# A change to a kernel

A Trainium2 kernel in Tile for eight cores. Each change is traced through the code before it is run; then its result is given, and at the end why.

## The inputs

From the reference program:

~~~python
kernel_name = 'mk_decoder_preln_d1_seqx_r8_2e1750'
~~~

The reference program's inputs, by name, type and shape, before any split over the cores:

~~~text
x: bfloat16 [16, 128, 256]
ctx_512: bfloat16 [16, 128, 64]
L0_attn_Wq: bfloat16 [256, 256]
L0_attn_Wk: bfloat16 [256, 64]
L0_attn_Wv: bfloat16 [256, 64]
L0_attn_Wo: bfloat16 [256, 256]
L0_attn_bo: bfloat16 [256]
L0_xattn_q_norm_w: bfloat16 [256]
L0_xattn_k_norm_w: bfloat16 [64]
L0_xattn_w_out: bfloat16 [256, 256]
L0_ffn_router_w: bfloat16 [256, 8]
L0_ffn_w1: bfloat16 [8, 256, 1024]
L0_ffn_w2: bfloat16 [8, 512, 256]
L0_ffn_w_gate: bfloat16 [256, 1024]
L0_ffn_w_up: bfloat16 [256, 1024]
L0_ffn_w_down: bfloat16 [1024, 256]
~~~

## The kernel

This version passes the check below.

~~~python
import numpy as np
import ml_dtypes
import concourse.bass as bass
import concourse.tile as tile
from concourse import mybir
F32 = mybir.dt.float32
BF16 = mybir.dt.bfloat16
F16 = mybir.dt.float16
U32 = mybir.dt.uint32
ACTF = mybir.ActivationFunctionType
ALU = mybir.AluOpType
EPS = 1e-5
GRP = [list(range(8))]
def input_shard_spec():
    ax = ("core_a", "core_b", "hbm")
    return {"x": (ax, None, None), "ctx_512": (ax, None, None)}
def _rope_tables():
    inv = (1.0 / np.float32(10000.0) ** (np.arange(0, 16, 2, dtype=np.float32) / np.float32(16))).astype(np.float32)
    fr = np.outer(np.arange(128, dtype=np.float32), inv).astype(np.float32)
    emb = np.concatenate([fr, fr], -1)
    return np.cos(emb).astype(np.float32), np.sin(emb).astype(np.float32)
def kernel(tc: tile.TileContext, ins: dict, outs: list) -> None:
    nc = tc.nc
    bf = ml_dtypes.bfloat16
    cos, sin = _rope_tables()
    k_i = np.arange(128)[:, None]
    q_i = np.arange(128)[None, :]
    mask = np.where(k_i <= q_i, 0.0, -1e30).astype(np.float32)
    c_bf = np.concatenate([np.eye(128, dtype=np.float32), np.tile(mask, (1, 4))], 1).astype(bf)
    c_f = np.concatenate([cos, sin, np.tile(np.arange(8, dtype=np.float32)[None], (128, 1))], 1).astype(np.float32)
    cbf_d = nc.inline_tensor(c_bf, name="cbf")
    c16_d = nc.inline_tensor(np.eye(128, dtype=np.float16), name="c16")
    cf_d = nc.inline_tensor(c_f, name="cf")
    out = outs[0]
    with (
        tc.sbuf_pool(name="w", bufs=1) as wp,
        tc.sbuf_pool(name="s", bufs=4) as sp,
        tc.sbuf_pool(name="a", bufs=2) as ap,
        tc.psum_pool(name="pr", bufs=1) as ppr,
        tc.psum_pool(name="pb", bufs=6) as pb,
    ):
        x_sb = [wp.tile([128, 256], BF16, name=f"x_sb{b}") for b in range(2)]
        nc.sync.dma_start(out=x_sb[0][:], in_=ins["x"][0, :, :])
        ident16 = wp.tile([128, 128], F16, name="ident16")
        nc.scalar.dma_start(out=ident16[:], in_=c16_d[:, :])
        nc.sync.dma_start(out=x_sb[1][:], in_=ins["x"][1, :, :])
        wq0 = wp.tile([128, 2, 256], BF16, name="wq0")
        wk0 = wp.tile([128, 2, 64], BF16, name="wk0")
        wv = wp.tile([128, 2, 64], BF16, name="wv")
        nc.scalar.dma_start(out=wq0[:], in_=ins["L0_attn_Wq"].rearrange("(c p) n -> p c n", p=128))
        nc.sync.dma_start(out=wk0[:], in_=ins["L0_attn_Wk"].rearrange("(c p) n -> p c n", p=128))
        cbf = wp.tile([128, 640], BF16, name="cbf_sb")
        nc.scalar.dma_start(out=cbf[:], in_=cbf_d[:, :])
        nc.sync.dma_start(out=wv[:], in_=ins["L0_attn_Wv"].rearrange("(c p) n -> p c n", p=128))
        bo = wp.tile([1, 256], BF16, name="bo")
        nc.scalar.dma_start(out=bo[:], in_=ins["L0_attn_bo"][:].unsqueeze(0))
        ctx = wp.tile([128, 2, 64], BF16, name="ctx")
        nc.gpsimd.dma_start(out=ctx[:], in_=ins["ctx_512"].rearrange("b t c -> t b c"))
        cf = wp.tile([128, 40], F32, name="cf_sb")
        nc.gpsimd.dma_start(out=cf[:], in_=cf_d[:, :])
        qw = wp.tile([128, 256], BF16, name="qw")
        kw = wp.tile([128, 64], BF16, name="kw")
        nc.gpsimd.dma_start(out=kw[:], in_=ins["L0_xattn_k_norm_w"][:].partition_broadcast(128))
        nc.gpsimd.dma_start(out=qw[:], in_=ins["L0_xattn_q_norm_w"][:].partition_broadcast(128))
        wo = wp.tile([128, 2, 256], BF16, name="wo")
        nc.sync.dma_start(out=wo[:], in_=ins["L0_attn_Wo"].rearrange("(c p) n -> p c n", p=128))
        wx = wp.tile([128, 2, 256], BF16, name="wx")
        nc.sync.dma_start(out=wx[:], in_=ins["L0_xattn_w_out"].rearrange("(c p) n -> p c n", p=128))
        rw = wp.tile([128, 2, 8], BF16, name="rw")
        nc.sync.dma_start(out=rw[:], in_=ins["L0_ffn_router_w"].rearrange("(c p) n -> p c n", p=128))
        wg = wp.tile([128, 2, 1024], BF16, name="wg")
        wu = wp.tile([128, 2, 1024], BF16, name="wu")
        wd = wp.tile([128, 8, 256], BF16, name="wd")
        nc.sync.dma_start(out=wg[:], in_=ins["L0_ffn_w_gate"].rearrange("(c p) n -> p c n", p=128))
        nc.sync.dma_start(out=wu[:], in_=ins["L0_ffn_w_up"].rearrange("(c p) n -> p c n", p=128))
        nc.sync.dma_start(out=wd[:], in_=ins["L0_ffn_w_down"].rearrange("(c p) n -> p c n", p=128))
        w1 = []
        w2 = []
        for e in range(8):
            t1 = wp.tile([128, 2, 1024], BF16, name=f"w1_{e}")
            t2 = wp.tile([128, 4, 256], BF16, name=f"w2_{e}")
            nc.sync.dma_start(out=t1[:], in_=ins["L0_ffn_w1"][e, :, :].rearrange("(c p) n -> p c n", p=128))
            nc.sync.dma_start(out=t2[:], in_=ins["L0_ffn_w2"][e, :, :].rearrange("(c p) n -> p c n", p=128))
            w1.append(t1)
            w2.append(t2)
        ident = cbf[:, 0:128]
        maskb = cbf[:, 128:640]
        cos_t = cf[:, 0:16]
        sin_t = cf[:, 16:32]
        iota8 = cf[:, 32:40]
        mhalf = wp.tile([128, 1], F32, name="mhalf")
        nc.gpsimd.memset(mhalf[:], -0.5)
        ones1 = wp.tile([1, 128], BF16, name="ones1")
        nc.gpsimd.memset(ones1[:], 1.0)
        wq = wp.tile([128, 2, 4, 4, 32], BF16, name="wq")
        wk = wp.tile([128, 2, 4, 32], BF16, name="wk")
        nc.vector.memset(wq[:], 0.0)
        nc.vector.memset(wk[:], 0.0)
        va = []
        vx = []
        for b in range(2):
            t = wp.tile([128, 4, 17], F16, name=f"va{b}")
            nc.gpsimd.memset(t[:, :, 16:17], 1.0)
            va.append(t)
            t = wp.tile([128, 4, 17], BF16, name=f"vx{b}")
            nc.gpsimd.memset(t[:, :, 16:17], 1.0)
            vx.append(t)
        nc.vector.tensor_copy(
            wk[:, :, :, 0:16].rearrange("p c g d -> p (c g) d"), wk0[:].rearrange("p c (g d) -> p (c g) d", g=4)
        )
        for kc in range(2):
            nc.scalar.copy(wq[:, kc, :, :, 0:16], wq0[:, kc, :].rearrange("p (g s d) -> p s g d", g=4, s=4))
        res = [ppr.tile([128, 256], F32, name=f"res{b}") for b in range(2)]
        cs = wp.tile([128, 4, 4, 2, 16], F16, name="cs")
        wxT = wp.tile([128, 2, 256], BF16, name="wxT")
        kxT = [wp.tile([128, 128], F16, name=f"kxT{b}") for b in range(2)]
        def layernorm(src, dst, c_eps):
            st = sp.tile([128, 6], F32, name="st")
            mv = sp.tile([128, 2], F32, name="mv")
            rs = sp.tile([128, 1], F32, name="rs")
            nc.vector.bn_stats(st[:], src)
            nc.vector.bn_aggr(mv[:], st[:])
            nc.gpsimd.tensor_scalar(rs[:], mv[:, 1:2], c_eps, None, op0=ALU.add)
            nc.gpsimd.tensor_tensor(rs[:], rs[:], mhalf[:], op=ALU.pow)
            nc.vector.tensor_scalar(dst, src, mv[:, 0:1], rs[:], op0=ALU.subtract, op1=ALU.mult)
        def setup_k():
            ksq = wp.tile([128, 2, 64], F32, name="ksq")
            kss = wp.tile([128, 2], F32, name="kss")
            krs = wp.tile([128, 2], F32, name="krs")
            for b in range(2):
                nc.vector.scalar_tensor_tensor(
                    ksq[:, b, :],
                    ctx[:, b, :],
                    1.0 / 64,
                    ctx[:, b, :],
                    op0=ALU.mult,
                    op1=ALU.mult,
                    accum_out=kss[:, b : b + 1],
                )
            nc.gpsimd.tensor_scalar(kss[:], kss[:], EPS, None, op0=ALU.add)
            nc.gpsimd.tensor_tensor(krs[:], kss[:], mhalf[:].to_broadcast([128, 2]), op=ALU.pow)
            for b in range(2):
                t = wp.tile([128, 64], F32, name=f"kkw{b}")
                nc.gpsimd.tensor_scalar(t[:], ctx[:, b, :], krs[:, b : b + 1], None, op0=ALU.mult)
                nc.gpsimd.tensor_tensor(t[:], t[:], kw[:], op=ALU.mult)
                c = wp.tile([128, 4, 16], F32, name=f"kc{b}")
                s = wp.tile([128, 4, 16], F32, name=f"ks{b}")
                tv = t[:].rearrange("p (g d) -> p g d", g=4)
                nc.gpsimd.tensor_tensor(c[:], tv, cos_t.unsqueeze(1).to_broadcast([128, 4, 16]), op=ALU.mult)
                nc.gpsimd.tensor_tensor(s[:], tv, sin_t.unsqueeze(1).to_broadcast([128, 4, 16]), op=ALU.mult)
                kx = wp.tile([128, 4, 32], F16, name=f"kx{b}")
                nc.gpsimd.tensor_tensor(kx[:, :, 0:8], c[:, :, 0:8], s[:, :, 8:16], op=ALU.subtract)
                nc.gpsimd.tensor_tensor(kx[:, :, 8:16], c[:, :, 8:16], s[:, :, 0:8], op=ALU.add)
                nc.gpsimd.tensor_copy(kx[:, :, 16:24], kx[:, :, 8:16])
                nc.gpsimd.tensor_tensor(kx[:, :, 24:32], s[:, :, 8:16], c[:, :, 0:8], op=ALU.subtract)
                nc.gpsimd.tensor_copy(vx[b][:, :, 0:16], ctx[:, b, :].rearrange("p (g d) -> p g d", g=4))
                tp = pb.tile([128, 128], F16, name="tp", tag="b")
                nc.tensor.transpose(tp[:], kx[:].rearrange("p g d -> p (g d)"), ident16[:])
                nc.vector.tensor_copy(kxT[b][:], tp[:])
            qw_v = qw[:].rearrange("p (g s d) -> p s g d", g=4, s=4)
            for j, tab in enumerate((cos_t, sin_t)):
                nc.gpsimd.tensor_tensor(
                    cs[:, :, :, j, :], qw_v, tab.unsqueeze(1).unsqueeze(1).to_broadcast([128, 4, 4, 16]), op=ALU.mult
                )
            tp = pb.tile([128, 2, 256], BF16, name="tp", tag="b")
            for kc in range(2):
                for oc in range(2):
                    nc.tensor.transpose(
                        tp[:, kc, oc * 128 : (oc + 1) * 128], wx[:, oc, kc * 128 : (kc + 1) * 128], ident
                    )
            nc.scalar.copy(wxT[:], tp[:])
        def attend(qT, kT, kp, v, scale, wmat, b):
            P = ap.tile([128, 4, 512], F16, name="P")
            scs = []
            for g in range(4):
                sc = pb.tile([128, 512], F32, name="sc", tag="b")
                nc.tensor.matmul(sc[:], ident, maskb, start=True, stop=False)
                scs.append(sc)
                if g % 2 == 1:
                    for j in (g - 1, g):
                        nc.tensor.matmul(
                            scs[j][:],
                            kT[32 * j : 32 * j + kp, :],
                            qT[32 * j : 32 * j + kp, :, :].rearrange("p s q -> p (s q)"),
                            start=False,
                            stop=True,
                            tile_position=(32 * j, 0),
                        )
                        nc.scalar.activation(P[:, j, :], scs[j][:], ACTF.Exp, scale=scale)
                    yield
            o = pb.tile([128, 16, 17], F32, name="o", tag="b")
            rd = ap.tile([128, 16], F32, name="rd")
            cx = ap.tile([128, 16, 16], F16, name="cx")
            for h in range(16):
                g, s = h // 4, h % 4
                nc.tensor.matmul(o[:, h, :], P[:, g, s * 128 : (s + 1) * 128], v[:, g, :], start=True, stop=True)
            nc.vector.reciprocal(rd[:], o[:, :, 16])
            nc.vector.tensor_tensor(cx[:], o[:, :, 0:16], rd[:].unsqueeze(2).to_broadcast([128, 16, 16]), op=ALU.mult)
            tp = pb.tile([128, 2, 128], F16, name="tp", tag="b")
            for kc in range(2):
                nc.tensor.transpose(
                    tp[:, kc, :], cx[:, kc * 8 : kc * 8 + 8, :].rearrange("p h d -> p (h d)"), ident16[:]
                )
            cxT = ap.tile([128, 2, 128], F16, name="cxT")
            nc.vector.tensor_copy(cxT[:], tp[:])
            for kc in range(2):
                nc.tensor.matmul(res[b][:], cxT[:, kc, :], wmat[:, kc, :], start=False, stop=False, skip_group_check=True)
            yield
        xT3 = [wp.tile([128, 2, 128], F16, name=f"xT3_{b}") for b in range(2)]
        G = [wp.tile([128, 8], F32, name=f"G{b}") for b in range(2)]
        def attention(b):
            xn = ap.tile([128, 256], F16, name="xn")
            layernorm(x_sb[b][:], xn[:], EPS)
            tp = pb.tile([128, 2, 128], F16, name="tp", tag="b")
            for kc in range(2):
                nc.tensor.transpose(tp[:, kc, :], xn[:, kc * 128 : (kc + 1) * 128], ident16[:])
            xnT = ap.tile([128, 2, 128], F16, name="xnT")
            nc.vector.tensor_copy(xnT[:], tp[:])
            yield
            kv = pb.tile([128, 192], F32, name="kv", tag="b")
            for kc in range(2):
                nc.tensor.matmul(
                    kv[:, 0:128],
                    wk[:, kc, :, :].rearrange("p g d -> p (g d)"),
                    xnT[:, kc, :],
                    start=(kc == 0),
                    stop=(kc == 1),
                )
            kT = ap.tile([128, 128], F16, name="kT")
            nc.vector.tensor_copy(kT[:], kv[:, 0:128])
            qp = pb.tile([128, 4, 128], F32, name="qp", tag="b")
            for s in range(4):
                for kc in range(2):
                    nc.tensor.matmul(
                        qp[:, s, :],
                        wq[:, kc, s, :, :].rearrange("p g d -> p (g d)"),
                        xnT[:, kc, :],
                        start=(kc == 0),
                        stop=(kc == 1),
                    )
            qT = ap.tile([128, 4, 128], F16, name="qT")
            nc.scalar.copy(qT[:], qp[:])
            vp = pb.tile([128, 64], F32, name="vp", tag="b")
            for kc in range(2):
                nc.tensor.matmul(vp[:], xnT[:, kc, :], wv[:, kc, :], start=(kc == 0), stop=(kc == 1))
            nc.vector.tensor_copy(va[b][:, :, 0:16], vp[:].rearrange("p (g d) -> p g d", g=4))
            nc.tensor.matmul(res[b][:], ident, x_sb[b][:], start=True, stop=False, skip_group_check=True)
            nc.tensor.matmul(res[b][:], ones1[:], bo[:], start=False, stop=False, skip_group_check=True)
            yield
            yield from attend(qT, kT, 16, va[b], 0.25, wo, b)
            c2 = EPS * EPS / (1 + EPS)
            xn = ap.tile([128, 256], F16, name="xn")
            layernorm(res[b][:], xn[:], c2)
            ab = ap.tile([128, 4, 4, 2, 16], F16, name="ab")
            xv = xn[:].rearrange("p (g s d) -> p s g d", g=4, s=4)
            for j in range(2):
                nc.vector.tensor_tensor(ab[:, :, :, j, :], xv, cs[:, :, :, j, :], op=ALU.mult)
            yield
            tp = pb.tile([128, 4, 128], F16, name="tp", tag="b")
            for s in range(4):
                nc.tensor.transpose(tp[:, s, :], ab[:, s, :, :, :].rearrange("p g j d -> p (g j d)"), ident16[:])
            qT = ap.tile([128, 4, 128], F16, name="qT")
            nc.vector.tensor_copy(qT[:], tp[:])
            yield
            yield from attend(qT, kxT[b], 32, vx[b], 0.25 * (1 + EPS) ** -0.5, wxT, b)
            xn = ap.tile([128, 256], F16, name="xn")
            layernorm(res[b][:], xn[:], EPS)
            tp = pb.tile([128, 2, 128], F16, name="tp", tag="b")
            for kc in range(2):
                nc.tensor.transpose(tp[:, kc, :], xn[:, kc * 128 : (kc + 1) * 128], ident16[:])
            nc.vector.tensor_copy(xT3[b][:], tp[:])
            yield
        def route(b):
            lp = pb.tile([128, 8], F32, name="lp", tag="b")
            for kc in range(2):
                nc.tensor.matmul(lp[:], xT3[b][:, kc, :], rw[:, kc, :], start=(kc == 0), stop=(kc == 1))
            lg = sp.tile([128, 8], F32, name="lg")
            nc.vector.tensor_copy(lg[:], lp[:])
            m8 = sp.tile([128, 8], F32, name="m8")
            i8 = sp.tile([128, 8], U32, name="i8")
            nc.vector.max(m8[:], lg[:])
            nc.vector.max_index(i8[:], m8[:], lg[:])
            i8f = sp.tile([128, 2], F32, name="i8f")
            nc.gpsimd.tensor_copy(i8f[:], i8[:, 0:2])
            d = sp.tile([128, 1], F32, name="d")
            nc.gpsimd.tensor_sub(d[:], m8[:, 0:1], m8[:, 1:2])
            th = sp.tile([128, 1], F32, name="th")
            nc.scalar.activation(th[:], d[:], ACTF.Tanh, scale=0.5)
            s12 = sp.tile([128, 2], F32, name="s12")
            nc.gpsimd.tensor_scalar(s12[:, 0:1], th[:], 0.5, 0.5, op0=ALU.mult, op1=ALU.add)
            nc.gpsimd.tensor_scalar(s12[:, 1:2], th[:], -0.5, 0.5, op0=ALU.mult, op1=ALU.add)
            g1 = sp.tile([128, 8], F32, name="g1")
            g2 = sp.tile([128, 8], F32, name="g2")
            nc.gpsimd.tensor_scalar(g1[:], iota8, i8f[:, 0:1], s12[:, 0:1], op0=ALU.is_equal, op1=ALU.mult)
            nc.gpsimd.tensor_scalar(g2[:], iota8, i8f[:, 1:2], s12[:, 1:2], op0=ALU.is_equal, op1=ALU.mult)
            nc.gpsimd.tensor_add(G[b][:], g1[:], g2[:])
        def glu(fg, fu, b):
            gp = pb.tile([128, 4, 128], F32, name="gp", tag="b")
            up = pb.tile([128, 4, 128], F32, name="up", tag="b")
            for pt, fn in ((gp, fg), (up, fu)):
                for c in range(4):
                    for kc in range(2):
                        nc.tensor.matmul(pt[:, c, :], fn(c, kc), xT3[b][:, kc, :], start=(kc == 0), stop=(kc == 1))
            sg = ap.tile([128, 4, 128], BF16, name="sg")
            nc.scalar.activation(sg[:], gp[:], ACTF.Silu)
            hT = ap.tile([128, 4, 128], BF16, name="hT")
            nc.vector.tensor_tensor(hT[:], sg[:], up[:], op=ALU.mult)
            return hT
        mine = [wp.tile([128, 256], BF16, name=f"mine{b}") for b in range(2)]
        acc = [wp.tile([128, 256], F32, name=f"acc{b}") for b in range(2)]
        def moe(b):
            for half in range(2):
                o = half * 512
                hT = glu(
                    lambda c, kc: wg[:, kc, o + c * 128 : o + (c + 1) * 128],
                    lambda c, kc: wu[:, kc, o + c * 128 : o + (c + 1) * 128],
                    b,
                )
                for c in range(4):
                    nc.tensor.matmul(
                        res[b][:],
                        hT[:, c, :],
                        wd[:, half * 4 + c, :],
                        start=False,
                        stop=(half == 1 and c == 3),
                        skip_group_check=True,
                    )
                if half == 0:
                    route(b)
            nc.scalar.copy(acc[b][:], res[b][:])
            for e in range(8):
                hT = glu(
                    lambda c, kc: w1[e][:, kc, c * 128 : (c + 1) * 128],
                    lambda c, kc: w1[e][:, kc, 512 + c * 128 : 512 + (c + 1) * 128],
                    b,
                )
                y = pb.tile([128, 256], F32, name="y", tag="b")
                for c in range(4):
                    nc.tensor.matmul(y[:], hT[:, c, :], w2[e][:, c, :], start=(c == 0), stop=(c == 3))
                dst = mine[b] if e == 7 else acc[b]
                nc.vector.scalar_tensor_tensor(
                    dst[:], y[:], G[b][:, e : e + 1], acc[b][:], op0=ALU.mult, op1=ALU.add
                )
        a0 = attention(0)
        a1 = attention(1)
        next(a0)
        next(a1)
        setup_k()
        done = False
        while True:
            r0 = next(a0, "end")
            r1 = next(a1, "end")
            if r0 == "end" and r1 == "end":
                break
        every = [wp.tile([128, 8, 256], BF16, name=f"every{b}") for b in range(2)]
        out_v = out.rearrange("(r b) t c -> b t r c", b=2)
        for b in range(2):
            moe(b)
            with tc.collective(replica_groups=GRP, shared_outs=[every[b][:]], sems=1) as cc:
                (recv,) = cc.sems
                inc = cc.remote_dma_broadcast_einops(
                    every[b][:], mine[b][:], remote_sem=recv, repeat="R p f -> S p R f"
                )
                cc.wait_inc(recv, inc, acquire=[every[b][:]])
            nc.sync.dma_start(out=out_v[b], in_=every[b][:])
~~~

## The check

Each version is built for the chip and then run in the instruction-level simulator with its race detector on. The run must end, and the outputs must be finite and agree with the reference within bounds. A version can fail by a data race, a semaphore race, a deadlock, NaN or inf, wrong values, a read of memory that it has not written, or a refusal by the build. The simulator fills memory that was never written with NaN and refuses most reads of bytes that still belong to an earlier tile. Tile gives a tile its slot at its first write; tiles of one tag take their slots in the order in which the code first writes them, while other ready work may be reordered; a deadlock over slots is found when the kernel is built.

## Change 1, to the kernel above

~~~diff
--- before.py
+++ after.py
@@ -40,81 +40,72 @@
         tc.psum_pool(name="pb", bufs=6) as pb,
     ):
         x_sb = [wp.tile([128, 256], BF16, name=f"x_sb{b}") for b in range(2)]
-        nc.sync.dma_start(out=x_sb[0][:], in_=ins["x"][0, :, :])
         ident16 = wp.tile([128, 128], F16, name="ident16")
-        nc.scalar.dma_start(out=ident16[:], in_=c16_d[:, :])
-        nc.sync.dma_start(out=x_sb[1][:], in_=ins["x"][1, :, :])
         wq0 = wp.tile([128, 2, 256], BF16, name="wq0")
         wk0 = wp.tile([128, 2, 64], BF16, name="wk0")
         wv = wp.tile([128, 2, 64], BF16, name="wv")
-        nc.scalar.dma_start(out=wq0[:], in_=ins["L0_attn_Wq"].rearrange("(c p) n -> p c n", p=128))
-        nc.sync.dma_start(out=wk0[:], in_=ins["L0_attn_Wk"].rearrange("(c p) n -> p c n", p=128))
         cbf = wp.tile([128, 640], BF16, name="cbf_sb")
-        nc.scalar.dma_start(out=cbf[:], in_=cbf_d[:, :])
-        nc.sync.dma_start(out=wv[:], in_=ins["L0_attn_Wv"].rearrange("(c p) n -> p c n", p=128))
         bo = wp.tile([1, 256], BF16, name="bo")
-        nc.scalar.dma_start(out=bo[:], in_=ins["L0_attn_bo"][:].unsqueeze(0))
         ctx = wp.tile([128, 2, 64], BF16, name="ctx")
-        nc.gpsimd.dma_start(out=ctx[:], in_=ins["ctx_512"].rearrange("b t c -> t b c"))
         cf = wp.tile([128, 40], F32, name="cf_sb")
-        nc.gpsimd.dma_start(out=cf[:], in_=cf_d[:, :])
         qw = wp.tile([128, 256], BF16, name="qw")
         kw = wp.tile([128, 64], BF16, name="kw")
-        nc.gpsimd.dma_start(out=kw[:], in_=ins["L0_xattn_k_norm_w"][:].partition_broadcast(128))
-        nc.gpsimd.dma_start(out=qw[:], in_=ins["L0_xattn_q_norm_w"][:].partition_broadcast(128))
         wo = wp.tile([128, 2, 256], BF16, name="wo")
-        nc.sync.dma_start(out=wo[:], in_=ins["L0_attn_Wo"].rearrange("(c p) n -> p c n", p=128))
         wx = wp.tile([128, 2, 256], BF16, name="wx")
-        nc.sync.dma_start(out=wx[:], in_=ins["L0_xattn_w_out"].rearrange("(c p) n -> p c n", p=128))
         rw = wp.tile([128, 2, 8], BF16, name="rw")
-        nc.sync.dma_start(out=rw[:], in_=ins["L0_ffn_router_w"].rearrange("(c p) n -> p c n", p=128))
         wg = wp.tile([128, 2, 1024], BF16, name="wg")
         wu = wp.tile([128, 2, 1024], BF16, name="wu")
         wd = wp.tile([128, 8, 256], BF16, name="wd")
-        nc.sync.dma_start(out=wg[:], in_=ins["L0_ffn_w_gate"].rearrange("(c p) n -> p c n", p=128))
-        nc.sync.dma_start(out=wu[:], in_=ins["L0_ffn_w_up"].rearrange("(c p) n -> p c n", p=128))
-        nc.sync.dma_start(out=wd[:], in_=ins["L0_ffn_w_down"].rearrange("(c p) n -> p c n", p=128))
-        w1 = []
-        w2 = []
+        w1 = [wp.tile([128, 2, 1024], BF16, name=f"w1_{e}") for e in range(8)]
+        w2 = [wp.tile([128, 4, 256], BF16, name=f"w2_{e}") for e in range(8)]
+        wq = wp.tile([128, 2, 4, 4, 32], BF16, name="wq")
+        wk = wp.tile([128, 2, 4, 32], BF16, name="wk")
+        mhalf = wp.tile([128, 1], F32, name="mhalf")
+        ones1 = wp.tile([1, 128], BF16, name="ones1")
+        va = [wp.tile([128, 4, 17], F16, name=f"va{b}") for b in range(2)]
+        vx = [wp.tile([128, 4, 17], BF16, name=f"vx{b}") for b in range(2)]
+        def rows(ap):
+            return ap.rearrange("(c p) n -> p c n", p=128)
+        nc.sync.dma_start(out=x_sb[0][:], in_=ins["x"][0, :, :])
+        nc.scalar.dma_start(out=cbf[:], in_=cbf_d[:, :])
+        nc.sync.dma_start(out=x_sb[1][:], in_=ins["x"][1, :, :])
+        nc.scalar.dma_start(out=ident16[:], in_=c16_d[:, :])
+        nc.sync.dma_start(out=wk0[:], in_=rows(ins["L0_attn_Wk"]))
+        nc.scalar.dma_start(out=wq0[:], in_=rows(ins["L0_attn_Wq"]))
+        nc.sync.dma_start(out=wv[:], in_=rows(ins["L0_attn_Wv"]))
+        nc.gpsimd.dma_start(out=ctx[:], in_=ins["ctx_512"].rearrange("b t c -> t b c"))
+        nc.gpsimd.dma_start(out=kw[:], in_=ins["L0_xattn_k_norm_w"][:].partition_broadcast(128))
+        nc.sync.dma_start(out=cf[:], in_=cf_d[:, :])
+        nc.sync.dma_start(out=qw[:], in_=ins["L0_xattn_q_norm_w"][:].partition_broadcast(128))
+        nc.sync.dma_start(out=bo[:], in_=ins["L0_attn_bo"][:].unsqueeze(0))
+        nc.sync.dma_start(out=wo[:], in_=rows(ins["L0_attn_Wo"]))
+        nc.sync.dma_start(out=wx[:], in_=rows(ins["L0_xattn_w_out"]))
+        nc.sync.dma_start(out=rw[:], in_=rows(ins["L0_ffn_router_w"]))
+        nc.sync.dma_start(out=wg[:], in_=rows(ins["L0_ffn_w_gate"]))
+        nc.sync.dma_start(out=wu[:], in_=rows(ins["L0_ffn_w_up"]))
+        nc.sync.dma_start(out=wd[:], in_=rows(ins["L0_ffn_w_down"]))
         for e in range(8):
-            t1 = wp.tile([128, 2, 1024], BF16, name=f"w1_{e}")
-            t2 = wp.tile([128, 4, 256], BF16, name=f"w2_{e}")
-            nc.sync.dma_start(out=t1[:], in_=ins["L0_ffn_w1"][e, :, :].rearrange("(c p) n -> p c n", p=128))
-            nc.sync.dma_start(out=t2[:], in_=ins["L0_ffn_w2"][e, :, :].rearrange("(c p) n -> p c n", p=128))
-            w1.append(t1)
-            w2.append(t2)
+            nc.sync.dma_start(out=w1[e][:], in_=rows(ins["L0_ffn_w1"][e, :, :]))
+            nc.sync.dma_start(out=w2[e][:], in_=rows(ins["L0_ffn_w2"][e, :, :]))
         ident = cbf[:, 0:128]
         maskb = cbf[:, 128:640]
         cos_t = cf[:, 0:16]
         sin_t = cf[:, 16:32]
         iota8 = cf[:, 32:40]
-        mhalf = wp.tile([128, 1], F32, name="mhalf")
+        nc.vector.memset(wk[:], 0.0)
+        nc.vector.memset(wq[:], 0.0)
         nc.gpsimd.memset(mhalf[:], -0.5)
-        ones1 = wp.tile([1, 128], BF16, name="ones1")
         nc.gpsimd.memset(ones1[:], 1.0)
-        wq = wp.tile([128, 2, 4, 4, 32], BF16, name="wq")
-        wk = wp.tile([128, 2, 4, 32], BF16, name="wk")
-        nc.vector.memset(wq[:], 0.0)
-        nc.vector.memset(wk[:], 0.0)
-        va = []
-        vx = []
         for b in range(2):
-            t = wp.tile([128, 4, 17], F16, name=f"va{b}")
-            nc.gpsimd.memset(t[:, :, 16:17], 1.0)
-            va.append(t)
-            t = wp.tile([128, 4, 17], BF16, name=f"vx{b}")
-            nc.gpsimd.memset(t[:, :, 16:17], 1.0)
-            vx.append(t)
-        nc.vector.tensor_copy(
-            wk[:, :, :, 0:16].rearrange("p c g d -> p (c g) d"), wk0[:].rearrange("p c (g d) -> p (c g) d", g=4)
-        )
-        for kc in range(2):
-            nc.scalar.copy(wq[:, kc, :, :, 0:16], wq0[:, kc, :].rearrange("p (g s d) -> p s g d", g=4, s=4))
+            nc.gpsimd.memset(va[b][:, :, 16:17], 1.0)
+            nc.gpsimd.memset(vx[b][:, :, 16:17], 1.0)
         res = [ppr.tile([128, 256], F32, name=f"res{b}") for b in range(2)]
         cs = wp.tile([128, 4, 4, 2, 16], F16, name="cs")
         wxT = wp.tile([128, 2, 256], BF16, name="wxT")
         kxT = [wp.tile([128, 128], F16, name=f"kxT{b}") for b in range(2)]
-        def layernorm(src, dst, c_eps):
+        ksc = wp.tile([128, 2], F32, name="ksc")
+        kx = wp.tile([128, 2, 4, 32], F16, name="kx")
+        def stats(src, c_eps):
             st = sp.tile([128, 6], F32, name="st")
             mv = sp.tile([128, 2], F32, name="mv")
             rs = sp.tile([128, 1], F32, name="rs")
@@ -122,11 +113,20 @@
             nc.vector.bn_aggr(mv[:], st[:])
             nc.gpsimd.tensor_scalar(rs[:], mv[:, 1:2], c_eps, None, op0=ALU.add)
             nc.gpsimd.tensor_tensor(rs[:], rs[:], mhalf[:], op=ALU.pow)
-            nc.vector.tensor_scalar(dst, src, mv[:, 0:1], rs[:], op0=ALU.subtract, op1=ALU.mult)
-        def setup_k():
+            return mv, rs
+        def normed(src, mv, rs):
+            xn = ap.tile([128, 256], F16, name="xn")
+            nc.vector.tensor_scalar(xn[:], src, mv[:, 0:1], rs[:], op0=ALU.subtract, op1=ALU.mult)
+            return xn
+        def pad_weights():
+            nc.vector.tensor_copy(
+                wk[:, :, :, 0:16].rearrange("p c g d -> p (c g) d"), wk0[:].rearrange("p c (g d) -> p (c g) d", g=4)
+            )
+            for kc in range(2):
+                nc.scalar.copy(wq[:, kc, :, :, 0:16], wq0[:, kc, :].rearrange("p (g s d) -> p s g d", g=4, s=4))
+        def setup_k_pool():
             ksq = wp.tile([128, 2, 64], F32, name="ksq")
             kss = wp.tile([128, 2], F32, name="kss")
-            krs = wp.tile([128, 2], F32, name="krs")
             for b in range(2):
                 nc.vector.scalar_tensor_tensor(
                     ksq[:, b, :],
@@ -137,57 +137,69 @@
                     op1=ALU.mult,
                     accum_out=kss[:, b : b + 1],
                 )
+            t = wp.tile([128, 2, 64], F32, name="kkw")
+            c = wp.tile([128, 8, 16], F32, name="kc")
+            s = wp.tile([128, 8, 16], F32, name="ks")
+            nc.gpsimd.tensor_tensor(t[:], ctx[:], kw[:].unsqueeze(1).to_broadcast([128, 2, 64]), op=ALU.mult)
+            tv = t[:].rearrange("p b (g d) -> p (b g) d", g=4)
+            nc.gpsimd.tensor_tensor(c[:], tv, cos_t.unsqueeze(1).to_broadcast([128, 8, 16]), op=ALU.mult)
+            nc.gpsimd.tensor_tensor(s[:], tv, sin_t.unsqueeze(1).to_broadcast([128, 8, 16]), op=ALU.mult)
+            kv = kx[:].rearrange("p b g d -> p (b g) d")
+            nc.gpsimd.tensor_tensor(kv[:, :, 0:8], c[:, :, 0:8], s[:, :, 8:16], op=ALU.subtract)
+            nc.gpsimd.tensor_tensor(kv[:, :, 8:16], c[:, :, 8:16], s[:, :, 0:8], op=ALU.add)
+            nc.gpsimd.tensor_tensor(kv[:, :, 16:24], c[:, :, 8:16], s[:, :, 0:8], op=ALU.add)
+            nc.gpsimd.tensor_tensor(kv[:, :, 24:32], s[:, :, 8:16], c[:, :, 0:8], op=ALU.subtract)
             nc.gpsimd.tensor_scalar(kss[:], kss[:], EPS, None, op0=ALU.add)
-            nc.gpsimd.tensor_tensor(krs[:], kss[:], mhalf[:].to_broadcast([128, 2]), op=ALU.pow)
+            nc.gpsimd.tensor_tensor(ksc[:], kss[:], mhalf[:].to_broadcast([128, 2]), op=ALU.pow)
+            nc.gpsimd.tensor_scalar(ksc[:], ksc[:], 0.25 * (1 + EPS) ** -0.5, None, op0=ALU.mult)
             for b in range(2):
-                t = wp.tile([128, 64], F32, name=f"kkw{b}")
-                nc.gpsimd.tensor_scalar(t[:], ctx[:, b, :], krs[:, b : b + 1], None, op0=ALU.mult)
-                nc.gpsimd.tensor_tensor(t[:], t[:], kw[:], op=ALU.mult)
-                c = wp.tile([128, 4, 16], F32, name=f"kc{b}")
-                s = wp.tile([128, 4, 16], F32, name=f"ks{b}")
-                tv = t[:].rearrange("p (g d) -> p g d", g=4)
-                nc.gpsimd.tensor_tensor(c[:], tv, cos_t.unsqueeze(1).to_broadcast([128, 4, 16]), op=ALU.mult)
-                nc.gpsimd.tensor_tensor(s[:], tv, sin_t.unsqueeze(1).to_broadcast([128, 4, 16]), op=ALU.mult)
-                kx = wp.tile([128, 4, 32], F16, name=f"kx{b}")
-                nc.gpsimd.tensor_tensor(kx[:, :, 0:8], c[:, :, 0:8], s[:, :, 8:16], op=ALU.subtract)
-                nc.gpsimd.tensor_tensor(kx[:, :, 8:16], c[:, :, 8:16], s[:, :, 0:8], op=ALU.add)
-                nc.gpsimd.tensor_copy(kx[:, :, 16:24], kx[:, :, 8:16])
-                nc.gpsimd.tensor_tensor(kx[:, :, 24:32], s[:, :, 8:16], c[:, :, 0:8], op=ALU.subtract)
                 nc.gpsimd.tensor_copy(vx[b][:, :, 0:16], ctx[:, b, :].rearrange("p (g d) -> p g d", g=4))
-                tp = pb.tile([128, 128], F16, name="tp", tag="b")
-                nc.tensor.transpose(tp[:], kx[:].rearrange("p g d -> p (g d)"), ident16[:])
-                nc.vector.tensor_copy(kxT[b][:], tp[:])
+        def setup_cs():
             qw_v = qw[:].rearrange("p (g s d) -> p s g d", g=4, s=4)
             for j, tab in enumerate((cos_t, sin_t)):
-                nc.gpsimd.tensor_tensor(
+                nc.vector.tensor_tensor(
                     cs[:, :, :, j, :], qw_v, tab.unsqueeze(1).unsqueeze(1).to_broadcast([128, 4, 4, 16]), op=ALU.mult
                 )
+        def setup_pe():
+            for b in range(2):
+                tp = pb.tile([128, 128], F16, name="tp", tag="b")
+                nc.tensor.transpose(tp[:], kx[:, b, :, :].rearrange("p g d -> p (g d)"), ident16[:])
+                nc.vector.tensor_copy(kxT[b][:], tp[:])
             tp = pb.tile([128, 2, 256], BF16, name="tp", tag="b")
             for kc in range(2):
                 for oc in range(2):
                     nc.tensor.transpose(
                         tp[:, kc, oc * 128 : (oc + 1) * 128], wx[:, oc, kc * 128 : (kc + 1) * 128], ident
                     )
-            nc.scalar.copy(wxT[:], tp[:])
-        def attend(qT, kT, kp, v, scale, wmat, b):
-            P = ap.tile([128, 4, 512], F16, name="P")
+            nc.vector.tensor_copy(wxT[:], tp[:])
+        def masks():
             scs = []
             for g in range(4):
                 sc = pb.tile([128, 512], F32, name="sc", tag="b")
                 nc.tensor.matmul(sc[:], ident, maskb, start=True, stop=False)
                 scs.append(sc)
-                if g % 2 == 1:
-                    for j in (g - 1, g):
-                        nc.tensor.matmul(
-                            scs[j][:],
-                            kT[32 * j : 32 * j + kp, :],
-                            qT[32 * j : 32 * j + kp, :, :].rearrange("p s q -> p (s q)"),
-                            start=False,
-                            stop=True,
-                            tile_position=(32 * j, 0),
-                        )
-                        nc.scalar.activation(P[:, j, :], scs[j][:], ACTF.Exp, scale=scale)
-                    yield
+            return scs
+        def transp(xn):
+            tp = pb.tile([128, 2, 128], F16, name="tp", tag="b")
+            for kc in range(2):
+                nc.tensor.transpose(tp[:, kc, :], xn[:, kc * 128 : (kc + 1) * 128], ident16[:])
+            return tp
+        def attend(scs, qT, kT, kp, v, scale, wmat, b):
+            P = ap.tile([128, 4, 512], F16, name="P")
+            if scs is None:
+                scs = masks()
+            for j in range(4):
+                nc.tensor.matmul(
+                    scs[j][:],
+                    kT[32 * j : 32 * j + kp, :],
+                    qT[32 * j : 32 * j + kp, :, :].rearrange("p s q -> p (s q)"),
+                    start=False,
+                    stop=True,
+                    tile_position=(32 * j, 0),
+                )
+            for j in range(4):
+                nc.scalar.activation(P[:, j, :], scs[j][:], ACTF.Exp, scale=scale)
+            yield
             o = pb.tile([128, 16, 17], F32, name="o", tag="b")
             rd = ap.tile([128, 16], F32, name="rd")
             cx = ap.tile([128, 16, 16], F16, name="cx")
@@ -196,27 +208,26 @@
                 nc.tensor.matmul(o[:, h, :], P[:, g, s * 128 : (s + 1) * 128], v[:, g, :], start=True, stop=True)
             nc.vector.reciprocal(rd[:], o[:, :, 16])
             nc.vector.tensor_tensor(cx[:], o[:, :, 0:16], rd[:].unsqueeze(2).to_broadcast([128, 16, 16]), op=ALU.mult)
-            tp = pb.tile([128, 2, 128], F16, name="tp", tag="b")
-            for kc in range(2):
-                nc.tensor.transpose(
-                    tp[:, kc, :], cx[:, kc * 8 : kc * 8 + 8, :].rearrange("p h d -> p (h d)"), ident16[:]
-                )
+            yield
+            tp = transp(cx[:].rearrange("p h d -> p (h d)"))
             cxT = ap.tile([128, 2, 128], F16, name="cxT")
             nc.vector.tensor_copy(cxT[:], tp[:])
             for kc in range(2):
                 nc.tensor.matmul(res[b][:], cxT[:, kc, :], wmat[:, kc, :], start=False, stop=False, skip_group_check=True)
-            yield
         xT3 = [wp.tile([128, 2, 128], F16, name=f"xT3_{b}") for b in range(2)]
         G = [wp.tile([128, 8], F32, name=f"G{b}") for b in range(2)]
         def attention(b):
-            xn = ap.tile([128, 256], F16, name="xn")
-            layernorm(x_sb[b][:], xn[:], EPS)
-            tp = pb.tile([128, 2, 128], F16, name="tp", tag="b")
-            for kc in range(2):
-                nc.tensor.transpose(tp[:, kc, :], xn[:, kc * 128 : (kc + 1) * 128], ident16[:])
+            scs = masks() if b == 0 else None
+            mv, rs = stats(x_sb[b][:], EPS)
+            yield
+            xn = normed(x_sb[b][:], mv, rs)
+            tp = transp(xn)
+            yield
             xnT = ap.tile([128, 2, 128], F16, name="xnT")
             nc.vector.tensor_copy(xnT[:], tp[:])
             yield
+            if b == 0:
+                pad_weights()
             kv = pb.tile([128, 192], F32, name="kv", tag="b")
             for kc in range(2):
                 nc.tensor.matmul(
@@ -226,8 +237,6 @@
                     start=(kc == 0),
                     stop=(kc == 1),
                 )
-            kT = ap.tile([128, 128], F16, name="kT")
-            nc.vector.tensor_copy(kT[:], kv[:, 0:128])
             qp = pb.tile([128, 4, 128], F32, name="qp", tag="b")
             for s in range(4):
                 for kc in range(2):
@@ -238,19 +247,21 @@
                         start=(kc == 0),
                         stop=(kc == 1),
                     )
+            for kc in range(2):
+                nc.tensor.matmul(kv[:, 128:192], xnT[:, kc, :], wv[:, kc, :], start=(kc == 0), stop=(kc == 1))
+            kT = ap.tile([128, 128], F16, name="kT")
+            nc.vector.tensor_copy(kT[:], kv[:, 0:128])
             qT = ap.tile([128, 4, 128], F16, name="qT")
             nc.scalar.copy(qT[:], qp[:])
-            vp = pb.tile([128, 64], F32, name="vp", tag="b")
-            for kc in range(2):
-                nc.tensor.matmul(vp[:], xnT[:, kc, :], wv[:, kc, :], start=(kc == 0), stop=(kc == 1))
-            nc.vector.tensor_copy(va[b][:, :, 0:16], vp[:].rearrange("p (g d) -> p g d", g=4))
+            nc.vector.tensor_copy(va[b][:, :, 0:16], kv[:, 128:192].rearrange("p (g d) -> p g d", g=4))
+            yield
             nc.tensor.matmul(res[b][:], ident, x_sb[b][:], start=True, stop=False, skip_group_check=True)
             nc.tensor.matmul(res[b][:], ones1[:], bo[:], start=False, stop=False, skip_group_check=True)
-            yield
-            yield from attend(qT, kT, 16, va[b], 0.25, wo, b)
+            yield from attend(scs, qT, kT, 16, va[b], 0.25, wo, b)
             c2 = EPS * EPS / (1 + EPS)
-            xn = ap.tile([128, 256], F16, name="xn")
-            layernorm(res[b][:], xn[:], c2)
+            mv, rs = stats(res[b][:], c2)
+            yield
+            xn = normed(res[b][:], mv, rs)
             ab = ap.tile([128, 4, 4, 2, 16], F16, name="ab")
             xv = xn[:].rearrange("p (g s d) -> p s g d", g=4, s=4)
             for j in range(2):
@@ -262,15 +273,13 @@
             qT = ap.tile([128, 4, 128], F16, name="qT")
             nc.vector.tensor_copy(qT[:], tp[:])
             yield
-            yield from attend(qT, kxT[b], 32, vx[b], 0.25 * (1 + EPS) ** -0.5, wxT, b)
-            xn = ap.tile([128, 256], F16, name="xn")
-            layernorm(res[b][:], xn[:], EPS)
-            tp = pb.tile([128, 2, 128], F16, name="tp", tag="b")
-            for kc in range(2):
-                nc.tensor.transpose(tp[:, kc, :], xn[:, kc * 128 : (kc + 1) * 128], ident16[:])
+            yield from attend(None, qT, kxT[b], 32, vx[b], ksc[:, b : b + 1], wxT, b)
+            mv, rs = stats(res[b][:], EPS)
+            yield
+            xn = normed(res[b][:], mv, rs)
+            tp = transp(xn)
             nc.vector.tensor_copy(xT3[b][:], tp[:])
-            yield
-        def route(b):
+        def route_pe(b):
             lp = pb.tile([128, 8], F32, name="lp", tag="b")
             for kc in range(2):
                 nc.tensor.matmul(lp[:], xT3[b][:, kc, :], rw[:, kc, :], start=(kc == 0), stop=(kc == 1))
@@ -284,6 +293,8 @@
             nc.gpsimd.tensor_copy(i8f[:], i8[:, 0:2])
             d = sp.tile([128, 1], F32, name="d")
             nc.gpsimd.tensor_sub(d[:], m8[:, 0:1], m8[:, 1:2])
+            return i8f, d
+        def route_end(b, i8f, d):
             th = sp.tile([128, 1], F32, name="th")
             nc.scalar.activation(th[:], d[:], ACTF.Tanh, scale=0.5)
             s12 = sp.tile([128, 2], F32, name="s12")
@@ -294,7 +305,24 @@
             nc.gpsimd.tensor_scalar(g1[:], iota8, i8f[:, 0:1], s12[:, 0:1], op0=ALU.is_equal, op1=ALU.mult)
             nc.gpsimd.tensor_scalar(g2[:], iota8, i8f[:, 1:2], s12[:, 1:2], op0=ALU.is_equal, op1=ALU.mult)
             nc.gpsimd.tensor_add(G[b][:], g1[:], g2[:])
-        def glu(fg, fu, b):
+        mine = [wp.tile([128, 256], BF16, name=f"mine{b}") for b in range(2)]
+        acc = [wp.tile([128, 256], F32, name=f"acc{b}") for b in range(2)]
+        def weights(u):
+            if u < 2:
+                o = u * 512
+                return (
+                    lambda c, kc: wg[:, kc, o + c * 128 : o + (c + 1) * 128],
+                    lambda c, kc: wu[:, kc, o + c * 128 : o + (c + 1) * 128],
+                    lambda c: wd[:, u * 4 + c, :],
+                )
+            e = u - 2
+            return (
+                lambda c, kc: w1[e][:, kc, c * 128 : (c + 1) * 128],
+                lambda c, kc: w1[e][:, kc, 512 + c * 128 : 512 + (c + 1) * 128],
+                lambda c: w2[e][:, c, :],
+            )
+        def glu(b, u):
+            fg, fu, _ = weights(u)
             gp = pb.tile([128, 4, 128], F32, name="gp", tag="b")
             up = pb.tile([128, 4, 128], F32, name="up", tag="b")
             for pt, fn in ((gp, fg), (up, fu)):
@@ -306,56 +334,25 @@
             hT = ap.tile([128, 4, 128], BF16, name="hT")
             nc.vector.tensor_tensor(hT[:], sg[:], up[:], op=ALU.mult)
             return hT
-        mine = [wp.tile([128, 256], BF16, name=f"mine{b}") for b in range(2)]
-        acc = [wp.tile([128, 256], F32, name=f"acc{b}") for b in range(2)]
-        def moe(b):
-            for half in range(2):
-                o = half * 512
-                hT = glu(
-                    lambda c, kc: wg[:, kc, o + c * 128 : o + (c + 1) * 128],
-                    lambda c, kc: wu[:, kc, o + c * 128 : o + (c + 1) * 128],
-                    b,
-                )
+        def down(b, u, hT):
+            _, _, fd = weights(u)
+            if u < 2:
                 for c in range(4):
                     nc.tensor.matmul(
-                        res[b][:],
-                        hT[:, c, :],
-                        wd[:, half * 4 + c, :],
-                        start=False,
-                        stop=(half == 1 and c == 3),
-                        skip_group_check=True,
+                        res[b][:], hT[:, c, :], fd(c), start=False, stop=(u == 1 and c == 3), skip_group_check=True
                     )
-                if half == 0:
-                    route(b)
-            nc.scalar.copy(acc[b][:], res[b][:])
-            for e in range(8):
-                hT = glu(
-                    lambda c, kc: w1[e][:, kc, c * 128 : (c + 1) * 128],
-                    lambda c, kc: w1[e][:, kc, 512 + c * 128 : 512 + (c + 1) * 128],
-                    b,
-                )
-                y = pb.tile([128, 256], F32, name="y", tag="b")
-                for c in range(4):
-                    nc.tensor.matmul(y[:], hT[:, c, :], w2[e][:, c, :], start=(c == 0), stop=(c == 3))
-                dst = mine[b] if e == 7 else acc[b]
-                nc.vector.scalar_tensor_tensor(
-                    dst[:], y[:], G[b][:, e : e + 1], acc[b][:], op0=ALU.mult, op1=ALU.add
-                )
-        a0 = attention(0)
-        a1 = attention(1)
-        next(a0)
-        next(a1)
-        setup_k()
-        done = False
-        while True:
-            r0 = next(a0, "end")
-            r1 = next(a1, "end")
-            if r0 == "end" and r1 == "end":
-                break
+                if u == 1:
+                    nc.scalar.copy(acc[b][:], res[b][:])
+                return
+            e = u - 2
+            y = pb.tile([128, 256], F32, name="y", tag="b")
+            for c in range(4):
+                nc.tensor.matmul(y[:], hT[:, c, :], fd(c), start=(c == 0), stop=(c == 3))
+            dst = mine[b] if e == 7 else acc[b]
+            nc.vector.scalar_tensor_tensor(dst[:], y[:], G[b][:, e : e + 1], acc[b][:], op0=ALU.mult, op1=ALU.add)
         every = [wp.tile([128, 8, 256], BF16, name=f"every{b}") for b in range(2)]
         out_v = out.rearrange("(r b) t c -> b t r c", b=2)
-        for b in range(2):
-            moe(b)
+        def send(b):
             with tc.collective(replica_groups=GRP, shared_outs=[every[b][:]], sems=1) as cc:
                 (recv,) = cc.sems
                 inc = cc.remote_dma_broadcast_einops(
@@ -363,3 +360,43 @@
                 )
                 cc.wait_inc(recv, inc, acquire=[every[b][:]])
             nc.sync.dma_start(out=out_v[b], in_=every[b][:])
+        ET = mybir.EngineType
+        with tc.manual_schedule(engines={ET.PE, ET.Activation, ET.DVE, ET.Pool}):
+            a0 = attention(0)
+            a1 = attention(1)
+            step = 0
+            d0 = d1 = False
+            while not d0:
+                d0 = next(a0, "end") == "end"
+                if not d0:
+                    d1 = next(a1, "end") == "end"
+                step += 1
+                if step == 3:
+                    setup_k_pool()
+                if step == 4:
+                    setup_cs()
+                if step == 6:
+                    setup_pe()
+            rt0 = route_pe(0)
+            pend = None
+            for u in range(20):
+                b, w = divmod(u, 10)
+                if u == 1:
+                    route_end(0, *rt0)
+                hT = glu(b, w)
+                if not d1:
+                    while next(a1, "end") != "end":
+                        break
+                    else:
+                        d1 = True
+                        rt1 = route_pe(1)
+                if u == 4:
+                    assert d1
+                    route_end(1, *rt1)
+                if pend is not None:
+                    down(*pend)
+                pend = (b, w, hT)
+                if u == 11:
+                    send(0)
+            down(*pend)
+            send(1)
~~~

### Trace

1. The hunks, in order.
- DMA block: tiles are declared first. `cbf` moves ahead of `ident16` on the scalar queue, and `cf`, `qw`, `bo` move to sync. `w1`/`w2` become list comprehensions, and the memsets keep their targets.
- `layernorm` splits into `stats` (st, mv, rs) and `normed` (xn). `pad_weights` takes the wk/wq copies.
- `setup_k` splits into `setup_k_pool`, `setup_cs` and `setup_pe`. `kx` becomes [128,2,4,32], and the key norm moves to `ksc` [128,2].
- `attend` takes ready `scs`. `masks()` writes four PSUM tiles of tag "b", early for b=0.
- `attention`: the v projection goes to `kv[:, 128:192]`, and yields move.
- `route` splits in two; `moe` becomes `weights`/`glu`/`down`/`send`.
- Driver: `tc.manual_schedule` on PE, Activation, DVE and Pool, a step loop and a 20-unit loop.

2. DMA block. Every loaded tile keeps one load: x_sb, wk0, wq0, wv, ctx, kw, cf, qw, bo, cbf, ident16, wo, wx, rw, wg, wu, wd, w1[e], w2[e]. The parameter `ap` of `rows` is local and does not hide the pool `ap`. Queue order matters only to time, since each reader depends on its own load. No unwritten tile arises here.

3. Are padding bytes written? `nc.vector.memset(wk[:], 0.0)` and the one for wq precede `pad_weights`, which runs in a0's fourth step just before the kv and qp matmuls. Columns 16:32 stay zero and 0:16 hold weights. Column 16 of va and vx gets 1.0 before the loop. Closed.

4. Yield counts. a0 pauses after 1 stats, 2 transposes, 3 xnT, 4 kv/qp/v copies, 5 exps, 6 cx, 7 second stats, 8 ab, 9 second qT, 10 exps, 11 cx, 12 third stats; call 13 ends. `step` is raised after both calls, so `setup_k_pool` follows round 3, `setup_cs` round 4 and `setup_pe` round 6. `cs` is first read in round 8, `kxT`, `ksc` and `vx` in rounds 10 and 11, `wxT` in round 12. All producers precede. At call 13 a1 is not advanced, so it rests after its third stats.

5. Does the odd `while ... break / else` finish a1? At u=0 `next(a1, "end")` runs normed, transp and the xT3[1] copy, and returns "end". The condition is false without a break, so `else` sets `d1 = True` and `rt1 = route_pe(1)`. At u=4 the assert holds and `rt1` exists. Closed.

6. PSUM slots, six of tag "b". If engine order is the written order, a PE write must never wait for a release written later on PE. Round 1: a0's masks take 4. Round 2: tp of a0 and tp of a1 make 6, which is exactly full. Round 3: the two xnT copies free 2. Round 4: a0's kv and qp fill 6; kT, va (DVE) and qT (ACT) release both before a1's kv and qp are written. Round 5: a0 scores, then four exps release its sc; a1's masks take the two free slots, then those freed by exps already written. No cycle so far.

7. Later slots. Round 6: o for a0, o for a1, then three tp in `setup_pe`, each with its copy written next. Round 10: a0 masks 4 and finishes its exps, then a1 masks 4, two free and the rest released by earlier ACT work. In the unit loop, u holds gp, up and the previous y; silu(u) and the hT multiply are written before gp(u+1). The last, u=19, followed by `down(*pend)`, has the same form. Closed: every release stands earlier in program order. PSUM banks: 6 plus two `res` make 8.

8. SBUF rotation, bufs=2. Trip u writes hT(u), then `down` reads hT(u-1). At u+1 the DVE write reuses the slot of hT(u-1), whose PE reads were written in trip u. sg is read by the DVE multiply in the same glu. xn, P, cx, qT and ab have one live tile per batch. mv and rs have at most two live of four. No deadlock.

9. Does the v group damage k in one bank? `kv[:, 128:192]` starts with `start=(kc == 0)` after the k group has ended with `stop`. The Trainium skill's PSUM page says a first matmul clears written-bits over the bank, not data; the k columns remain and nothing later adds to them. The v columns start with clear bits and then accumulate. The kT and va copies come after all four matmuls, both on DVE. Closed.

10. Early masks for b=0: each group stays open from round 1 to round 5 with `stop=False`. Could another start clear its bits? Each sc is one full bank (512 fp32), and its slot is held until exp. Intervening matmuls go to slots 5 and 6, so the score matmul accumulates. The four row tiles write four different banks, which avoids the row-tile collision that page warns of.

11. Is the normalisation moved to the right axis? Scores are `kT.T @ qT`, so the partition is the key and the free dimension is (s, query). The old code multiplied key row t by krs[t]. The new code scales partition t at `scale=ksc[:, b : b + 1]`, with ksc = (kss+EPS)^-0.5 · 0.25 · (1+EPS)^-0.5. The product is equal. The mask is scaled too, but -1e30 times a positive factor still gives exp 0. The ScalarE page allows a per-partition pointer scale; ksc is fp32 [128,1].

12. Key arithmetic: t = ctx·kw for both b. `p b (g d) -> p (b g) d` merges strides 64 and 16 legally, and c and s match [128,8,16]. Lanes 16:24 are now c[8:16]+s[0:8], the same value the old copy gave. `kx[:, b]` flattens to 128 columns. GpSimd touches only SBUF here, and each core stays on its own partitions.

13. New engines. `cs` on DVE: two SBUF inputs starting at partition 0 (same quadrant), three free dimensions, the form the `ab` product also has. `wxT` on DVE reads one PSUM operand, BF16, which is legal. `transp(cx...)` slices columns 0:128 and 128:256, which are heads 0-7 and 8-15.

14. MoE data. u<2 picks wg/wu and wd rows u·4+c; u=9 gives e=7 and writes `mine`. The closures bind their own u, o and e. `down(0,1)` at u=2 fills acc[0]; G[0] is written at u=1 and read at u=3. G[1] is written at u=4 and read at u=13. Both batches add eight experts once.

15. `res[b]`: x and bias, wo, wxT, then eight down matmuls, with only the first starting the bank. Stats read it between groups; each later matmul is ordered after those reads by tile dependencies.

16. Sends. `down(0,9)` runs at u=10, so `mine[0]` is complete before `send(0)` at u=11. Pool has no compute after route_end(1) at u=4, so a wait on Pool would hold back only `send(1)`, which follows `down(1,9)`. Each collective has its own receive semaphore and its own `every[b]`. The internals of the collective inside `manual_schedule` are not printed.

17. Weighing: no fault follows from the printed lines. The riskiest new access is the early mask group in four of six slots, closed by round 4, where `kv` and `qp` exactly fill the rest and their copies precede a1's. The forecast is a pass, with residual doubt about the collective under manual scheduling.

Verdict before the run: it passes the check (chance of passing: 84 in 100).

### Result

The version passed the check.

## Why change 1 passed

A near version deadlocked:

~~~text
concourse.bass_interp.DeadlockException: Deadlock detected!
Tile qp_272 (needed by I-273, InstMatmult from kernel.py::242) is waiting for a slot of tag 'b' of pool 'pb' (bufs=6); all of that tag's slots are held by kv_269, sc_213, sc_215, sc_217, sc_219, tp_242.
If the tiles on a line above must be live at the same time, raise bufs= for their tag or give some of them another tag.
Core 0, ins I-274, InstMatmult from kernel.py::242 deadlocked waiting for instruction I-273, InstMatmult from kernel.py::242 to start in instruction I-274
Core 0, ins I-275, InstMatmult from kernel.py::242 deadlocked waiting for instruction I-274, InstMatmult from kernel.py::242 to start in instruction I-275
[cut]
~~~

From that version to this one:

~~~diff
--- before.py
+++ after.py
@@ -226,4 +226,5 @@
             xnT = ap.tile([128, 2, 128], F16, name="xnT")
             nc.vector.tensor_copy(xnT[:], tp[:])
+            yield
             if b == 0:
                 pad_weights()
@@ -371,16 +372,16 @@
                     d1 = next(a1, "end") == "end"
                 step += 1
-                if step == 2:
+                if step == 3:
                     setup_k_pool()
-                if step == 3:
+                if step == 4:
                     setup_cs()
-                if step == 5:
+                if step == 6:
                     setup_pe()
-            rt = route_pe(0)
+            rt0 = route_pe(0)
             pend = None
             for u in range(20):
                 b, w = divmod(u, 10)
                 if u == 1:
-                    route_end(0, *rt)
+                    route_end(0, *rt0)
                 hT = glu(b, w)
                 if not d1:
@@ -389,8 +390,8 @@
                     else:
                         d1 = True
-                        rt = route_pe(1)
+                        rt1 = route_pe(1)
                 if u == 4:
                     assert d1
-                    route_end(1, *rt)
+                    route_end(1, *rt1)
                 if pend is not None:
                     down(*pend)
~~~

The six slots of tag "b" were the tight point. Round 1 has `masks()` hold four for a0, and round 2 adds one `tp` per batch, which fills all six. In round 3 both batches run `nc.vector.tensor_copy(xnT[:], tp[:])`, freeing two. The `yield` after that copy delays a0's `kv` and `qp` to round 4, after a1's copy has been written.

The near version lacks that `yield`. There a0 goes in the same round from its copy to `kv`, which takes the slot of a0's own `tp`, and then to `qp`. The message agrees: `qp_272` waits while `kv_269`, four `sc` tiles and `tp_242` hold all six. The message does not say whose `tp_242` is, but only two `tp` tiles have been written by then, and a0's copy, which stands before a1's on DVE, freed a0's slot for `kv`. So it is a1's.

Its release is a DVE copy written after a0's copy into `va`. That copy needs the v matmuls, which stand after `qp` on PE. PE therefore waits for DVE and DVE for PE. The DVE leg is read from the code, because the message is cut.

The rule, from the message and the code: under the manual order, a slot's release must not stand behind the write that needs the slot. Tile finds this deadlock, so no program reaches a chip. The other lines of the diff do not touch this wait: the step numbers follow the added round, and `rt0` and `rt1` mend a separate fault, in which `rt = route_pe(1)` at u=0 overwrote the value that `route_end(0, *rt)` reads at u=1.

The trace in hindsight. The forecast was right. Step 6 decided it: six slots full in round 2, two freed in round 3, `kv` and `qp` taking them in round 4. It names the two copies but not the `yield` that puts a1's before `qp`; step 17 credits only round 4.

Step 10 is false in one phrase: "Intervening matmuls go to slots 5 and 6". Two matmuls into `res[0]` also stand between a0's masks and scores, one with `start=True`. They use a separate bank, so the conclusion holds.

Step 16 left the collective's internals open. The pass settles that for the check, and `wait_inc` as called here itself executes nothing.

To carry over. When generators interleave on a nearly full PSUM tag under a manual engine order, count live slots at each resume, and check that every release needed stands before the write that needs it, following in-order waits across engines as well as on PE.
